# Reordering the attention steps: probability transposes, score matmuls, masking, merging and the mean-of-abs work

A Trainium2 kernel in raw Bass, reviewed for correctness before it was run.

## The reference

~~~python
import numpy as np
import jax
import jax.numpy as jnp
def _softmax(x, axis=-1):
    return jax.nn.softmax(x, axis=axis)
def _gelu(x):
    return jax.nn.gelu(x, approximate=True)
def _silu(x):
    return jax.nn.silu(x)
def _sigmoid(x):
    return jax.nn.sigmoid(x)
def _layernorm(x, axis=-1, eps=1e-05):
    m = jnp.mean(x, axis=axis, keepdims=True)
    v = jnp.var(x, axis=axis, keepdims=True)
    return (x - m) / jnp.sqrt(v + eps)
def _scatter_add(tgt, idx, src, axis=0):
    return tgt.at[idx].add(src)
def _segment_sum(src, seg, n):
    return jax.ops.segment_sum(src, seg, n)
kernel_name = 'mk_seq_preln_d1_jaxref_r8_e4fd31'
def setup_inputs(seed: int=0):
    np.random.seed(seed)
    _w = jnp.asarray
    def _L0_attn_setup():
        import jax, jax.numpy as jnp
        import numpy as np
        HIDDEN = 256
        NUM_HEADS = 16
        HEAD_DIM = 128
        WINDOW = 128
        ROPE_THETA = 10000.0
        B, L = (1, 512)
        def _apply_rotary(x, cos, sin):
            d2 = x.shape[-1] // 2
            x1, x2 = (x[..., :d2], x[..., d2:])
            return jnp.concatenate([x1 * cos - x2 * sin, x2 * cos + x1 * sin], axis=-1)
        key = jax.random.key(seed)
        k0, k1, k2, k3, k4 = jax.random.split(key, 5)
        s = 1.0 / np.sqrt(HIDDEN)
        return {'hidden_states': jax.random.normal(k0, (B, L, HIDDEN), dtype=jnp.float32), 'wq': jax.random.normal(k1, (HIDDEN, NUM_HEADS * HEAD_DIM), dtype=jnp.float32) * s, 'wk': jax.random.normal(k2, (HIDDEN, NUM_HEADS * HEAD_DIM), dtype=jnp.float32) * s, 'wv': jax.random.normal(k3, (HIDDEN, NUM_HEADS * HEAD_DIM), dtype=jnp.float32) * s, 'wo': jax.random.normal(k4, (NUM_HEADS * HEAD_DIM, HIDDEN), dtype=jnp.float32) * s}
    _L0_attn_in = _L0_attn_setup()
    def _L0_ffn_setup():
        import jax, jax.numpy as jnp
        import numpy as np
        EPS = 1e-08
        def _bit_quant(w):
            scale = jnp.maximum(jnp.mean(jnp.abs(w)), EPS)
            w_ternary = jnp.clip(jnp.round(w / scale), -1.0, 1.0)
            return w + jax.lax.stop_gradient(w_ternary - w)
        key = jax.random.key(seed)
        k = jax.random.split(key, 5)
        emb, dff = (256, 1024)
        B, S = (4, 256)
        x = jax.random.normal(k[0], (B, S, emb), dtype=jnp.float32)
        w1 = jax.random.normal(k[1], (dff, emb), dtype=jnp.float32) * 0.02
        b1 = jax.random.normal(k[2], (dff,), dtype=jnp.float32) * 0.02
        w2 = jax.random.normal(k[3], (emb, dff), dtype=jnp.float32) * 0.02
        b2 = jax.random.normal(k[4], (emb,), dtype=jnp.float32) * 0.02
        return {'x': x, 'w1': w1, 'b1': b1, 'w2': w2, 'b2': b2}
    _L0_ffn_in = _L0_ffn_setup()
    _d = {'L0_attn_hidden_states': _L0_attn_in['hidden_states'], 'L0_attn_wq': _L0_attn_in['wq'], 'L0_attn_wk': _L0_attn_in['wk'], 'L0_attn_wv': _L0_attn_in['wv'], 'L0_attn_wo': _L0_attn_in['wo'], 'L0_ffn_w1': _L0_ffn_in['w1'], 'L0_ffn_b1': _L0_ffn_in['b1'], 'L0_ffn_w2': _L0_ffn_in['w2'], 'L0_ffn_b2': _L0_ffn_in['b2']}
    _x0 = _d['L0_attn_hidden_states']
    _d['L0_attn_hidden_states'] = jax.random.normal(jax.random.fold_in(jax.random.key(seed), 1), (1, 1024, 256), dtype=_x0.dtype)
    del _x0
    return _d
def reference(L0_attn_hidden_states, L0_attn_wq, L0_attn_wk, L0_attn_wv, L0_attn_wo, L0_ffn_w1, L0_ffn_b1, L0_ffn_w2, L0_ffn_b2):
    def _L0_attn_ref(hidden_states, wq, wk, wv, wo):
        import jax, jax.numpy as jnp
        import numpy as np
        HIDDEN = 256
        NUM_HEADS = 16
        HEAD_DIM = 128
        WINDOW = 128
        ROPE_THETA = 10000.0
        B, L = (1, 512)
        def _apply_rotary(x, cos, sin):
            d2 = x.shape[-1] // 2
            x1, x2 = (x[..., :d2], x[..., d2:])
            return jnp.concatenate([x1 * cos - x2 * sin, x2 * cos + x1 * sin], axis=-1)
        Bsz, Ln, _ = hidden_states.shape
        dtype = hidden_states.dtype
        scale = HEAD_DIM ** (-0.5)
        def split_heads(x):
            return x.reshape(Bsz, Ln, NUM_HEADS, HEAD_DIM).transpose(0, 2, 1, 3)
        q = split_heads(hidden_states @ wq)
        k = split_heads(hidden_states @ wk)
        v = split_heads(hidden_states @ wv)
        inv_freq = 1.0 / ROPE_THETA ** (jnp.arange(0, HEAD_DIM, 2, dtype=jnp.float32) / HEAD_DIM)
        pos = jnp.arange(Ln, dtype=jnp.float32)
        freqs = pos[:, None] * inv_freq[None, :]
        cos = jnp.cos(freqs).astype(dtype)
        sin = jnp.sin(freqs).astype(dtype)
        q = _apply_rotary(q, cos, sin)
        k = _apply_rotary(k, cos, sin)
        q_pos = jnp.arange(Ln)[:, None]
        k_pos = jnp.arange(Ln)[None, :]
        valid = (k_pos > q_pos - WINDOW) & (k_pos <= q_pos)
        neg = jnp.finfo(dtype).min
        attn = jnp.einsum('bhqd,bhkd->bhqk', q, k) * scale
        attn = jnp.where(valid, attn, neg)
        attn = jax.nn.softmax(attn, axis=-1)
        out = jnp.einsum('bhqk,bhkd->bhqd', attn, v)
        out = out.transpose(0, 2, 1, 3).reshape(Bsz, Ln, NUM_HEADS * HEAD_DIM)
        return out @ wo
    def _L0_ffn_ref(x, w1, b1, w2, b2):
        import jax, jax.numpy as jnp
        import numpy as np
        EPS = 1e-08
        def _bit_quant(w):
            scale = jnp.maximum(jnp.mean(jnp.abs(w)), EPS)
            w_ternary = jnp.clip(jnp.round(w / scale), -1.0, 1.0)
            return w + jax.lax.stop_gradient(w_ternary - w)
        w1q = _bit_quant(w1)
        w2q = _bit_quant(w2)
        h = jnp.einsum('bsd,fd->bsf', x, w1q) + b1
        h = jax.nn.gelu(h, approximate=False)
        return jnp.einsum('bsf,df->bsd', h, w2q) + b2
    x = L0_attn_hidden_states
    x = x + _L0_attn_ref(_layernorm(x, axis=-1), L0_attn_wq, L0_attn_wk, L0_attn_wv, L0_attn_wo)
    x = x + _L0_ffn_ref(_layernorm(x, axis=-1), L0_ffn_w1, L0_ffn_b1, L0_ffn_w2, L0_ffn_b2)
    return x
_drawn_inputs = setup_inputs
def setup_inputs(seed=0):
    import zlib
    import numpy as np
    out = dict(_drawn_inputs(seed))
    spreads = {}
    factors = {'L0_ffn_b1': 42.62, 'L0_ffn_b2': 64.0}
    for name, (base, spread) in spreads.items():
        noise = np.random.default_rng([zlib.crc32(name.encode()), seed]).standard_normal(out[name].shape)
        drawn = base * np.exp(spread * noise) if base else spread * noise
        out[name] = jnp.asarray(drawn.astype(out[name].dtype))
    for name, factor in factors.items():
        out[name] = (out[name] * factor).astype(out[name].dtype)
    return out
~~~

## The kernel before

This version passed the check below.

Parts that the change does not touch are left out, as marked.

~~~python
from contextlib import ExitStack
import concourse.bass as bass
from concourse import mybir
P = 128
ALU = mybir.AluOpType
ACT = mybir.ActivationFunctionType
AX = mybir.AxisListType
F32 = mybir.dt.float32
F32R = mybir.dt.float32r
BIG = 3.4028234663852886e38
def preln_block_kernel(nc, x, wq, wk, wv, wo, w1t, b1, w2t, b2, cos_t, sin_t, in_prev, mask_t, ident, out):
    T, D = x.shape
    HD = P
    HEADS = wq.shape[1] // HD
    PAIRS = HEADS // 2
    NT = T // P
    KD = D // P
    F = w1t.shape[1]
    NF = F // P
    HALF = T // 2
    SCALE = float(HD) ** -0.5
    EPS_LN = 1e-5
    EPS_Q = 1e-8
    NW = D * F
    CHUNKS = 4 * HEADS
    STEPS = 4 * HEADS
    assert T == 1024 and D == 256 and F == 1024
    with ExitStack() as ctx:
        def sb(name, shape, dt=F32):
            return ctx.enter_context(nc.sbuf_tensor(name, shape, dt))
        def bank(name):
            return ctx.enter_context(nc.psum_tensor(name, [P, 512], F32))
        def sem(name):
            return ctx.enter_context(nc.semaphore(name))
# ... lines 35 to 65 left out
        def rot_hi(head, w):
            return gT_hi[:, 2 * (head % 2) + w]
        def rot_lo(head, w):
            return gT_lo[:, 2 * (head % 2) + w]
        def oT_hi(head):
            return gT_hi[:, 4 + head % 4]
        def oT_lo(head):
            return gT_lo[:, 4 + head % 4]
        w1_raw = sb("w1_raw", [P, KD * F])
        w2_raw = sb("w2_raw", [P, NF * D])
# ... lines 76 to 89 left out
        PR = [bank(f"PR{i}") for i in range(2)]
        SC = [bank(f"SC{i}") for i in range(2)]
        PT = bank("PT")
        OT = bank("OT")
        VO = [bank(f"VO{i}") for i in range(2)]
# ... lines 95 to 109 left out
        aggr_done = sem("aggr_done")
        var_ready = sem("var_ready")
        rstd_ready = sem("rstd_ready")
        xn_ready = sem("xn_ready")
        xt_ready = sem("xt_ready")
        xt_hi_done = sem("xt_hi_done")
        xt_lo_done = sem("xt_lo_done")
        qkhi_done = sem("qkhi_done")
        qklo_done = sem("qklo_done")
        vhi_done = sem("vhi_done")
        vlo_done = sem("vlo_done")
        ohi_done = sem("ohi_done")
        olo_done = sem("olo_done")
        proj_done = sem("proj_done")
        cos_done = sem("cos_done")
        sin_done = sem("sin_done")
        rot_done = sem("rot_done")
        rothi_done = sem("rothi_done")
        rotlo_done = sem("rotlo_done")
        scores_done = sem("scores_done")
        merged = sem("merged")
        negmax_done = sem("negmax_done")
        exp_done = sem("exp_done")
        rinv_done = sem("rinv_done")
        scaled = sem("scaled")
        pt_done = sem("pt_done")
        pt_masked = sem("pt_masked")
        pv_done = sem("pv_done")
        othi_done = sem("othi_done")
        otlo_done = sem("otlo_done")
        v_done = sem("v_done")
        v_copied = sem("v_copied")
        wo_done = sem("wo_done")
        wo_added = sem("wo_added")
        abs_done = sem("abs_done")
        mean_done = sem("mean_done")
        mean_read = sem("mean_read")
        thr_done = sem("thr_done")
        below_done = sem("below_done")
        tern_done = sem("tern_done")
        h_done = sem("h_done")
        gelu_done = sem("gelu_done")
        ghi_done = [sem("ghi_dve"), sem("ghi_act")]
        glo_done = sem("glo_done")
        b2_added = sem("b2_added")
        y_done = sem("y_done")
        fin_done = sem("fin_done")
        out_done = sem("out_done")
        LP = STEPS - 8
        def step(n):
            if n < LP:
                return n // 4, n % 4
            s = n - LP
            return 2 * PAIRS - 2 + s // 2 % 2, 2 * (s // 4) + s % 2
        def chunk(m):
            if m < LP:
                return m // 4, m % 4
            s = m - LP
            return 2 * PAIRS - 2 + s // 2 % 2, 2 * (s // 4) + s % 2
        step_of = {step(n): n for n in range(STEPS)}
        chunk_of = {chunk(m): m for m in range(CHUNKS)}
        def fills(n):
            if n >= LP:
                e = 4 * PAIRS
                return ((("v", e - 3),), (("v", e - 2),), (("v", e - 1),), (("o", e - 8),), (("o", e - 7),),
                        (("o", e - 4), ("o", e - 3)), (("o", e - 6),), (("o", e - 5),))[n - LP]
            if n < 2:
                return (("v", n + 2),)
            p, s = n // 8, n % 8
            if s == 7:
                return (("v", 4 * p + 4),)
            if s < 3:
                return (("v", 4 * p + s + 1),) if p > 0 else ()
            return (("o", 4 * p + s - 7),) if p > 0 else ()
        in_banks = [("v", 0), ("v", 1)] + [f for n in range(STEPS) for f in fills(n)]
        in_banks += [("o", 4 * PAIRS - 2), ("o", 4 * PAIRS - 1)]
        o_at = {i: at for at, i in enumerate(i for kind, i in in_banks if kind == "o")}
        def before_in_bank(kind, i):
            at = in_banks.index((kind, i))
            earlier = [f for f in in_banks[:at] if f[1] % 2 == i % 2]
            return earlier[-1] if earlier else None
        def ot_bank(n):
            return VO[n % 2] if 2 <= n <= 5 else OT
        def half_of(c):
            return slice((c // 2) * HALF, (c // 2 + 1) * HALF)
        MEANS_AT = 20
        BELOW_AT = 25
        PIECES = 8
        def piece(k, i):
            w = (w1_raw, w2_raw)[k][:] if i is None else (w1_raw, w2_raw)[k][:, i * 512:(i + 1) * 512]
            d = (w1_sb, w2_sb)[k][:].rearrange("p a b -> p (a b)")[:, i * 512:(i + 1) * 512]
            return w, d
        hb = [PR[0], PR[1], SC[0], SC[1]]
        yb = [VO[0], VO[1], SC[0], SC[1], VO[0], VO[1], PT, OT]
        xt_banks = {(0, 0): SC, (0, 1): SC, (1, 0): PR, (1, 1): [PT, OT]}
        block = ctx.enter_context(nc.Block())
        @block.sync
        def _(sp):
            xv = x.rearrange("(t p) d -> p t d", p=P)
            ov = out.rearrange("(t p) d -> p t d", p=P)
            def load_head(head):
                a = head % 2
                for w, src in ((0, wq), (1, wk)):
                    s = src.rearrange("(k p) n -> p k n", p=P)
                    sp.dma_start(qk_raw[a][:, w], s[:, :, head * HD:(head + 1) * HD]).then_inc(qk_in[a], 16)
            def load_v(pair):
                s = wv.rearrange("(k p) n -> p k n", p=P)
                sp.dma_start(v_raw[:], s[:, :, pair * 2 * HD:(pair + 1) * 2 * HD]).then_inc(v_in, 16)
            def load_o(pair):
                s = wo[pair * 2 * HD:(pair + 1) * 2 * HD, :].rearrange("(a p) n -> p a n", p=P)
                sp.dma_start(o_raw[:], s).then_inc(o_in, 16)
            def load_table(half, table):
                hs = slice(half * HALF, (half + 1) * HALF)
                if table is cos_sb:
                    sp.dma_start(cos_sb[:, hs], cos_t[:, hs]).then_inc(cos_in[half], 16)
                else:
                    for to, fr in ((0, HD // 2), (HD // 2, 0)):
                        sp.dma_start(sin_sb[to:to + HD // 2, hs], sin_t[fr:fr + HD // 2, hs]).then_inc(sin_in[half], 16)
            def load_w12(i):
                if i < 4:
                    fs = slice(i * F // 4, (i + 1) * F // 4)
                    sp.dma_start(w1_raw[:].rearrange("p (k f) -> p k f", k=KD)[:, :, fs],
                                 w1t.rearrange("(k p) f -> p k f", p=P)[:, :, fs]).then_inc(w12_in, 16)
                else:
                    fs = slice((i - 4) * NF // 4, (i - 3) * NF // 4)
                    sp.dma_start(w2_raw[:].rearrange("p (f n) -> p f n", f=NF)[:, fs],
                                 w2t.rearrange("(f p) n -> p f n", p=P)[:, fs]).then_inc(w12_in, 16)
            def swap(m):
                sp.wait_ge(sin_done, m + 1)
                for to, fr in ((0, HD // 2), (HD // 2, 0)):
                    sp.dma_start(swapped[m % 2][to:to + HD // 2, :],
                                 by_sin[m % 2][fr:fr + HD // 2, :]).then_inc(swap_in[m % 2], 16)
            for i in range(2):
                sp.dma_start(xres[:, 2 * i:2 * i + 2], xv[:, 2 * i:2 * i + 2]).then_inc(x_in[i], 16)
            load_head(0)
            sp.dma_start(ident_sb[:], ident).then_inc(ident_in, 16)
            for i in range(2, 4):
                sp.dma_start(xres[:, 2 * i:2 * i + 2], xv[:, 2 * i:2 * i + 2]).then_inc(x_in[i], 16)
            load_table(0, sin_sb)
            load_v(0)
            load_table(0, cos_sb)
            load_table(1, sin_sb)
            load_head(1)
            load_table(1, cos_sb)
            sp.dma_start(in_prev_sb[:], in_prev).then_inc(mask_in, 16)
            sp.dma_start(mask_sb[:].rearrange("p b q -> p (b q)"), mask_t).then_inc(mask_in, 16)
            swap(0)
            swap(1)
            sp.wait_ge(qklo_done, 1)
            load_head(2)
            swap(2)
            swap(3)
            sp.wait_ge(vlo_done, 1)
            load_v(1)
            sp.wait_ge(qklo_done, 2)
            load_head(3)
            load_o(0)
            for n in range(STEPS - 4):
                p, s = n // 8, n % 8
                swap(n + 4)
                if 1 <= n <= 8:
                    load_w12(n - 1)
                if n == 10:
                    sp.dma_start(b1_sb[:], b1).then_inc(bias_in, 16)
                    sp.dma_start(b2_sb[:], b2.rearrange("(a d) -> a d", a=1).broadcast_to([P, D])).then_inc(bias_in, 16)
                if s == 3 and p < PAIRS - 2:
                    sp.wait_ge(qklo_done, 2 * p + 3)
                    load_head(2 * p + 4)
                if s == 7 and p < PAIRS - 2:
                    sp.wait_ge(qklo_done, 2 * p + 4)
                    load_head(2 * p + 5)
                if s == 5 and p < PAIRS - 2:
                    sp.wait_ge(vlo_done, p + 2)
                    load_v(p + 2)
                if s == 1 and p > 0:
                    sp.wait_ge(olo_done, p)
                    load_o(p)
# ... lines 287 to 292 left out
        def _(pe):
            mm = nc.tensor.matmul
            def transpose_x(ln, half):
                banks = xt_banks[ln, half]
                if ln == 0 and half == 1:
                    pe.wait_ge(xt_lo_done, 2)
                if ln == 1 and half == 0:
                    pe.wait_ge(cos_done, CHUNKS)
                if ln == 1 and half == 1:
                    pe.wait_ge(pt_masked, STEPS)
                    pe.wait_ge(otlo_done, STEPS)
                for t in range(4):
                    pe.wait_ge(xn_ready, ln * NT + half * 4 + t + 1)
# ... lines 306 to 313 left out
            def bank_free(kind, i):
                user = before_in_bank(kind, i)
                if user is not None:
                    pe.wait_ge(*((v_copied, user[1] + 1) if user[0] == "v" else (wo_added, o_at[user[1]] + 1)))
            def project(m, split=None):
# ... lines 319 to 325 left out
                for kd in range(KD):
                    if split is not None:
                        pe.wait_ge(xt_lo_done, split + kd + 1)
                    for wt, xt in ((qk_lo[a], xT_hi), (qk_hi[a], xT_lo), (qk_hi[a], xT_hi)):
# ... lines 330 to 377 left out
                    for p_, (q, k) in enumerate(terms):
                        last = mm(SC[n % 2][:, o0:(i + 1) * 256], q[:, t * P:(t + 1) * P], k[:, k0 * P:(t + 1) * P],
                                  start=(p_ == 0), stop=(p_ == 2))
                last.then_inc(scores_done, 1)
            def transpose_probs(n):
                pe.wait_ge(scaled, n + 1)
                if n > 0:
                    pe.wait_ge(pt_masked, n)
                if n == MEANS_AT:
                    pe.wait_ge(mean_read, 2)
                for i in range(2):
                    last = nc.tensor.transpose(PT[:, i * P:(i + 1) * P], probs[n % 2][:, i], ident_sb[:])
                last.then_inc(pt_done, 1)
            def weigh_v(n):
                head, j = step(n)
                a = head % 2
                pe.wait_ge(pt_masked, n + 1)
                pe.wait_ge(v_copied, 4 * (head // 2) + j + 1)
                if n in (2, 3):
                    bank_free("v", n + 2)
                elif n > 0:
                    pe.wait_ge(otlo_done, {4: 3, 5: 4, 6: 2}.get(n, n))
                for i in range(2):
                    t = 2 * j + i
                    b0 = 1 if t == 0 else 0
                    for b in range(b0, 2):
                        last = mm(ot_bank(n)[:, i * P:(i + 1) * P], v_sb[:, t - 1 + b, a * HD:(a + 1) * HD],
                                  probsT[:, i, b], start=(b == b0), stop=(b == 1))
                last.then_inc(pv_done, 1)
            def means_of_abs():
                pe.wait_ge(abs_done, 8)
                pe.wait_ge(pt_masked, MEANS_AT - 1)
                mm(PT[:, 256:264], mean_ones[:], abs_sum[:].rearrange("p k i -> p (k i)"),
                   start=True, stop=True).then_inc(mean_done, 1)
            def fill(n):
                for kind, i in fills(n):
                    (project_v if kind == "v" else project_out)(i)
            def ffn1(k):
                half, f = k // NF, k % NF
                if k == 0:
                    pe.wait_ge(tern_done, 4)
                if k in (2, 3):
                    pe.wait_ge(exp_done, 2 * STEPS)
                if k >= 4:
                    pe.wait_ge(glo_done, k - 3)
                if k in (10, 11):
                    pe.wait_ge(fin_done, k - 7)
                for kd in range(KD):
                    if f == 0:
                        pe.wait_ge(xt_lo_done, (2 + half) * KD + kd + 1)
                    for p_, xt in enumerate((xT_lo, xT_hi)):
                        last = mm(hb[k % 4][:], w1_sb[:, kd, f * P:(f + 1) * P],
                                  xt[:, kd, half * HALF:(half + 1) * HALF],
                                  start=(kd == 0 and p_ == 0), stop=(kd == KD - 1 and p_ == 1))
                last.then_inc(h_done, 1)
            def ffn2(g):
                tiles = (2 * g, 2 * g + 1)
                if g == 0:
                    pe.wait_ge(tern_done, 8)
                    pe.wait_ge(wo_added, 4 * PAIRS)
                if g == 2:
                    pe.wait_ge(fin_done, 2)
                if g == 3:
                    pe.wait_ge(xt_lo_done, 4 * KD)
                for f in range(NF):
                    if g % 2 == 0 or f == NF - 1:
                        pe.wait_ge(glo_done, (g // 2) * NF + f + 1)
                    for t in tiles:
                        for p_, gt in enumerate((gT_lo, gT_hi)):
                            last = mm(yb[t][:, 0:256], gt[:, f, t * P:(t + 1) * P], w2_sb[:, f],
                                      start=(f == 0 and p_ == 0), stop=(f == NF - 1 and p_ == 1))
                        if f == NF - 1:
                            last.then_inc(y_done, 1)
            pe.wait_ge(consts_set, 1)
            keep_warm(VO[0], 13)
            pe.wait_ge(ident_in, 16)
            transpose_x(0, 0)
            keep_warm(VO[0], 7)
            project(0, 0)
            project(1)
            project_v(0)
            project_v(1)
            transpose_x(0, 1)
            project(2, KD)
            for n in range(STEPS):
                scores(n)
                if n == 0:
                    project(3)
                    fill(0)
                if n == MEANS_AT:
                    means_of_abs()
                if n > 0:
                    transpose_probs(n - 1)
                if n + 4 < CHUNKS:
                    project(n + 4)
                if n == STEPS - 1:
                    transpose_x(1, 0)
                if n > 0:
                    fill(n)
                    weigh_v(n - 1)
            ffn1(0)
            ffn1(1)
            transpose_probs(STEPS - 1)
            ffn1(2)
            weigh_v(STEPS - 1)
            ffn1(3)
            project_out(4 * PAIRS - 2)
            ffn1(4)
            project_out(4 * PAIRS - 1)
            for k in range(5, NF):
                ffn1(k)
            ffn2(0)
            transpose_x(1, 1)
            ffn2(1)
            for k in range(NF, 2 * NF):
                ffn1(k)
            ffn2(2)
            ffn2(3)
        @block.scalar
        def _(act):
            copy = nc.scalar.copy
            def xt_hi(ln, half):
                banks = xt_banks[ln, half]
                for kd in range(KD):
                    act.wait_ge(xt_ready, ln * 4 + half * 2 + kd + 1)
                    copy(xT_hi[:, kd, half * HALF:(half + 1) * HALF], banks[kd][:]).then_inc(xt_hi_done, 1)
            def qkhi(head):
                a = head % 2
                act.wait_ge(qk_in[a], 32 * (head // 2 + 1))
                if head >= 2:
                    act.wait_ge(proj_done, 4 * (head - 1))
                copy(qk_hi[a][:], qk_raw[a][:]).then_inc(qkhi_done, 1)
            def vhi(pair):
                act.wait_ge(v_in, 16 * (pair + 1))
                if pair > 0:
                    act.wait_ge(v_done, 4 * pair)
                copy(v_hi[:], v_raw[:]).then_inc(vhi_done, 1)
            def ohi(pair):
                act.wait_ge(o_in, 16 * (pair + 1))
                if pair > 1:
                    act.wait_ge(wo_done, 4 * (pair - 1))
                copy(o_hi[pair % 2][:], o_raw[:]).then_inc(ohi_done, 1)
            def rothi(m):
                head, c = chunk(m)
                act.wait_ge(rot_done, m + 1)
                copy(rot_hi(head, c % 2)[:, half_of(c)], turn[m % 4][:]).then_inc(rothi_done, 1)
            def exps(n):
                act.wait_ge(negmax_done, n + 1)
                for i in range(2):
                    nc.scalar.activation(probs[n % 2][:, i], SC[n % 2][:, i * 256 + P:(i + 1) * 256], ACT.Exp,
                                         bias=negmax[:, n % 2, i:i + 1],
                                         accum_out=rowsum[:, n % 2, i:i + 1]).then_inc(exp_done, 1)
            def scale_probs(n):
                act.wait_ge(rinv_done, n + 1)
                for i in range(2):
                    last = nc.scalar.activation(probs[n % 2][:, i], probs[n % 2][:, i], ACT.Copy,
                                                scale=rinv[:, n % 2, i:i + 1])
                last.then_inc(scaled, 1)
            def copy_v(v):
                c = v % 4
                act.wait_ge(v_done, v + 1)
                copy(v_sb[:, 2 * c:2 * c + 2], VO[v % 2][:].rearrange("p (t n) -> p t n", t=2)).then_inc(v_copied, 1)
            def ot_hi(n):
                head, j = step(n)
                act.wait_ge(pv_done, n + 1)
                copy(oT_hi(head)[:, 2 * j * P:(2 * j + 2) * P], ot_bank(n)[:, 0:256]).then_inc(othi_done, 1)
            def abs_sums(i):
                act.wait_ge(w12_in, 16 * 8)
                raw, dest = piece(i // 4, i % 4)
                nc.scalar.activation(dest, raw, ACT.Abs,
                                     accum_out=abs_sum[:, i // 4, i % 4:i % 4 + 1]).then_inc(abs_done, 1)
            def gelu(k):
                act.wait_ge(h_done, k + 1)
                nc.scalar.activation(hb[k % 4][:], hb[k % 4][:], ACT.Gelu,
                                     bias=b1_sb[:, k % NF:k % NF + 1]).then_inc(gelu_done, 1)
            def ghi(k):
                hs = slice((k // NF) * HALF, (k // NF + 1) * HALF)
# ... lines 555 to 565 left out
            copy_v(1)
            for n in range(STEPS):
                p, s = n // 8, n % 8
                if n >= 2:
                    ot_hi(n - 2)
                if n == STEPS - 1:
                    xt_hi(1, 0)
                exps(n)
                if n == STEPS - 1:
                    ot_hi(n - 1)
                    nc.scalar.preload_act_table(ACT.Gelu)
# ... lines 577 to 583 left out
                if n + 3 < CHUNKS:
                    rothi(n + 3)
                if s == 1 and p < PAIRS - 1:
                    qkhi(2 * p + 2)
                if s == 3 and p < PAIRS - 1:
                    vhi(p + 1)
                if s == (4 if p == PAIRS - 2 else 5) and p < PAIRS - 1:
                    qkhi(2 * p + 3)
                if s == 7 and p < PAIRS - 1:
                    ohi(p)
                if s == 2 and p == PAIRS - 1:
                    ohi(p)
                if 10 <= n < 18:
                    abs_sums(n - 10)
            act.wait_ge(bias_in, 32)
            for k in range(2 * NF):
                gelu(k)
                if k == 1:
                    ot_hi(STEPS - 1)
                if k % 2 == 1:
                    ghi(k)
# ... lines 605 to 607 left out
        def _(dve):
# ... lines 609 to 634 left out
            def times_table(dest, m, table):
                c = chunk(m)[1]
                if c % 2 == 0:
                    return nc.vector.scalar_tensor_tensor(dest[:], PR[m % 2][:], SCALE, table[:, half_of(c)],
                                                          ALU.mult, ALU.mult)
                return tt(dest[:], PR[m % 2][:], table[:, half_of(c)], ALU.mult)
            def times_sin(m):
                dve.wait_ge(proj_done, m + 1)
# ... lines 643 to 653 left out
            def rotlo(m):
                head, c = chunk(m)
                dve.wait_ge(rothi_done, m + 1)
                tt(rot_lo(head, c % 2)[:, half_of(c)], turn[m % 4][:], rot_hi(head, c % 2)[:, half_of(c)].bitcast(F32),
                   ALU.subtract).then_inc(rotlo_done, 1)
            def merge(n):
                j = step(n)[1]
                dve.wait_ge(scores_done, n + 1)
# ... lines 662 to 671 left out
            def inverse_sum(n):
                dve.wait_ge(exp_done, 2 * n + 2)
                nc.vector.reciprocal(rinv[:, n % 2], rowsum[:, n % 2]).then_inc(rinv_done, 1)
            def mask_pt(n):
                dve.wait_ge(pt_done, n + 1)
                if n > 0:
                    dve.wait_ge(pv_done, n)
                tt(probsT[:], PT[:, 0:256].rearrange("p (i q) -> p i q", i=2).unsqueeze(2).broadcast_to([P, 2, 2, P]),
                   mask_sb[:].unsqueeze(1).broadcast_to([P, 2, 2, P]), ALU.mult).then_inc(pt_masked, 1)
            def ot_lo(n):
                head, j = step(n)
                dve.wait_ge(othi_done, n + 1)
                ts = slice(2 * j * P, (2 * j + 2) * P)
                tt(oT_lo(head)[:, ts], ot_bank(n)[:, 0:256], oT_hi(head)[:, ts].bitcast(F32), ALU.subtract).then_inc(otlo_done, 1)
            def add_out(w):
                c = w % 4
                dve.wait_ge(wo_done, o_at[w] + 1)
                ts = slice(2 * c, 2 * c + 2)
                tt(xres[:, ts], VO[w % 2][:].rearrange("p (t d) -> p t d", t=2), xres[:, ts], ALU.add).then_inc(wo_added, 1)
            def mean_sums():
                dve.wait_ge(mean_done, 1)
                for k in range(2):
                    nc.vector.tensor_reduce(mean_abs[:, k:k + 1], PT[:, 256 + 4 * k:260 + 4 * k], AX.X,
                                            ALU.add).then_inc(mean_read, 1)
            def thresholds():
                dve.wait_ge(mean_read, 2)
                nc.vector.tensor_scalar(thr[:, :, 0], mean_abs[:], EPS_Q, 0.5, ALU.max, ALU.mult)
                nc.vector.tensor_scalar(thr[:, :, 1], mean_abs[:], EPS_Q, -0.5, ALU.max, ALU.mult).then_inc(thr_done, 1)
            def ternary(i):
                raw, dest = piece(i // 4, i % 4)
                dve.wait_ge(below_done, i + 1)
                if i == 0:
                    dve.wait_ge(thr_done, 1)
                nc.vector.scalar_tensor_tensor(dest, raw, thr[:, i // 4, 0:1], dest.bitcast(F32), ALU.is_gt,
                                               ALU.subtract).then_inc(tern_done, 1)
            def ghi(k):
                hs = slice((k // NF) * HALF, (k // NF + 1) * HALF)
                dve.wait_ge(gelu_done, k + 1)
                nc.vector.tensor_copy(gT_hi[:, k % NF, hs], hb[k % 4][:]).then_inc(ghi_done[0], 1)
            def glo(k):
                hs = slice((k // NF) * HALF, (k // NF + 1) * HALF)
                dve.wait_ge(ghi_done[k % 2], k // 2 + 1)
                tt(gT_lo[:, k % NF, hs], hb[k % 4][:], gT_hi[:, k % NF, hs].bitcast(F32),
                   ALU.subtract).then_inc(glo_done, 1)
            def finish(t):
                dve.wait_ge(b2_added, t + 1)
                dve.wait_ge(y_done, t + 1)
                tt(final[:, t], yb[t][:, 0:256], xres[:, t], ALU.add).then_inc(fin_done, 1)
            nc.vector.memset(mean_ones[:], 1.0 / NW)
            nc.vector.memset(minus_half[:], -0.5).then_inc(consts_set, 1)
            for t in range(4):
                tile_stats(0, t)
            moments(0, 0)
            normalise(0, 0)
            tile_stats(0, 4)
            tile_stats(0, 5)
            xt_lo(0, 0)
            tile_stats(0, 6)
            tile_stats(0, 7)
            moments(0, 1)
            dve.wait_ge(sin_in[0], 32)
            times_sin(0)
            dve.wait_ge(cos_in[0], 16)
            times_cos(0)
            times_sin(1)
            times_cos(1)
            normalise(0, 1)
            rotate(0)
            rotate(1)
            xt_lo(0, 1)
            rotlo(0)
            rotlo(1)
            dve.wait_ge(nothing_set, 1)
            dve.wait_ge(mask_in, 32)
            nc.vector.copy_predicated(no_prev[:], in_prev_sb[:], nothing[:]).then_inc(no_prev_set, 1)
            dve.wait_ge(sin_in[1], 32)
            times_sin(2)
            dve.wait_ge(cos_in[1], 16)
            times_cos(2)
            dve.wait_ge(no_prev_set, 1)
            for n in range(STEPS):
                if n == STEPS - 2:
                    add_out(4 * PAIRS - 3)
                    tile_stats(1, 2)
                    tile_stats(1, 3)
                    moments(1, 0)
                if n == STEPS - 1:
                    ot_lo(n - 2)
                merge(n)
                if n > 0:
                    mask_pt(n - 1)
                if n == MEANS_AT:
                    mean_sums()
                if 1 < n < STEPS - 1:
                    ot_lo(n - 2)
                if n == 0:
                    times_sin(3)
                    times_cos(3)
                if n == STEPS - 2:
                    normalise(1, 0)
                if n + 4 < CHUNKS:
                    times_sin(n + 4)
                inverse_sum(n)
                if n + 4 < CHUNKS:
                    times_cos(n + 4)
                if n <= LP + 4:
                    for kind, w in fills(n - 1):
                        if kind == "o" and n > 0:
                            add_out(w)
                if n == LP + 4:
                    add_out(4 * PAIRS - 7)
                if n == STEPS - 3:
                    add_out(4 * PAIRS - 4)
                    tile_stats(1, 0)
                    tile_stats(1, 1)
                if n == STEPS - 2:
                    add_out(4 * PAIRS - 6)
                if n == MEANS_AT:
                    thresholds()
                i = (n - BELOW_AT - 1) // 2
                if n > BELOW_AT and (n - BELOW_AT) % 2 == 1 and i < PIECES:
                    ternary(i)
            xt_lo(1, 0)
            add_out(4 * PAIRS - 5)
            ot_lo(STEPS - 2)
            mask_pt(STEPS - 1)
            ghi(0)
            glo(0)
            ot_lo(STEPS - 1)
            glo(1)
            add_out(4 * PAIRS - 2)
            ghi(2)
            glo(2)
            glo(3)
            tile_stats(1, 4)
            tile_stats(1, 5)
            add_out(4 * PAIRS - 1)
            tile_stats(1, 6)
            tile_stats(1, 7)
            moments(1, 1)
            ghi(4)
            glo(4)
            normalise(1, 1)
            glo(5)
            ghi(6)
            glo(6)
            glo(7)
            xt_lo(1, 1)
            for t in range(4):
                finish(t)
            for k in range(NF, 2 * NF, 2):
                ghi(k)
                glo(k)
                glo(k + 1)
            for t in range(4, NT):
                finish(t)
        @block.gpsimd
        def _(pool):
            tt = nc.gpsimd.tensor_tensor
            def rsqrt(ln, half):
                hs = slice(half * 4, half * 4 + 4)
                pool.wait_ge(var_ready, 2 * ln + half + 1)
                tt(rstd[:, hs], var_eps[:, hs], minus_half[:, hs], ALU.pow).then_inc(rstd_ready, 1)
            def qklo(head):
                a = head % 2
                pool.wait_ge(qkhi_done, head + 1)
                tt(qk_lo[a][:], qk_raw[a][:], qk_hi[a][:].bitcast(F32), ALU.subtract).then_inc(qklo_done, 1)
            def vlo(pair):
                pool.wait_ge(vhi_done, pair + 1)
                tt(v_lo[:], v_raw[:], v_hi[:].bitcast(F32), ALU.subtract).then_inc(vlo_done, 1)
            def olo(pair):
                pool.wait_ge(ohi_done, pair + 1)
                tt(o_lo[pair % 2][:], o_raw[:], o_hi[pair % 2][:].bitcast(F32), ALU.subtract).then_inc(olo_done, 1)
            def rotate(m):
                pool.wait_ge(swap_in[m % 2], 32 * (m // 2 + 1))
                pool.wait_ge(cos_done, m + 1)
                tt(turn[m % 4][:], turn[m % 4][:], swapped[m % 2][:], ALU.add).then_inc(rot_done, 1)
            def rotlo(m):
                head, c = chunk(m)
# ... lines 851 to 869 left out
            pool.wait_ge(rotlo_done, 2)
            for n in range(STEPS - 2):
                p, s = n // 8, n % 8
                rotlo(n + 2)
                if n + 3 < CHUNKS:
                    rotate(n + 3)
                if s == 2 and p < PAIRS - 1:
                    qklo(2 * p + 2)
                if s == 4 and p < PAIRS - 1:
                    vlo(p + 1)
                if s == (5 if p == PAIRS - 2 else 6) and p < PAIRS - 1:
                    qklo(2 * p + 3)
                if s == 0 and p > 0:
                    olo(p - 1)
                if s == 3 and p == PAIRS - 1:
                    olo(p)
                if n >= BELOW_AT and (n - BELOW_AT) % 2 == 0 and (n - BELOW_AT) // 2 < PIECES:
                    below((n - BELOW_AT) // 2)
            rsqrt(1, 0)
# ... lines 889 to 895 left out
def tables(T, HD):
# ... lines 897 to 903 left out
    mask_t = np.concatenate([prev.T, ~prev.T], 1)
    return {"cos_t": np.concatenate([c, c], 0), "sin_t": np.concatenate([-s, s], 0),
            "in_prev": prev.astype(np.int32), "mask_t": mask_t.astype(np.float32), "ident": np.eye(HD, dtype=np.float32)}
def kernel(L0_attn_hidden_states, L0_attn_wq, L0_attn_wk, L0_attn_wv, L0_attn_wo, L0_ffn_w1, L0_ffn_b1, L0_ffn_w2,
# ... lines 908 to 917 left out
    args = {k: nc.dram_tensor(f"in_{k}", v.shape, mybir.dt.from_np(v.dtype), kind="ExternalInput").ap()
            for k, v in arrays.items()}
    out = nc.dram_tensor("out_y", x[0].shape, F32, kind="ExternalOutput").ap()
    preln_block_kernel(nc, out=out, **args)
    r = run(nc, [{f"in_{k}": v for k, v in arrays.items()}], core_ids=[0])
    return r.results[0]["out_y"].reshape(x.shape)
~~~

## The change

In the steady steps 8 to 60 the tensor engine transposes the previous step's probabilities before it computes the new scores, and the vector engine masks the previous transpose before it merges the new scores. This starts the chain from masked probabilities to the value matmul earlier in each step. The small matmul for the mean absolute weight, and the reduction that reads it, move to the head of step 20 so that they still fit around the transpose. The first steps and the last three keep the old order.

~~~diff
--- before.py
+++ after.py
@@ -191,8 +191,10 @@
         def ot_bank(n):
             return VO[n % 2] if 2 <= n <= 5 else OT
         def half_of(c):
             return slice((c // 2) * HALF, (c // 2 + 1) * HALF)
+        def turned_first(n):
+            return 8 <= n < STEPS - 3
         MEANS_AT = 20
         BELOW_AT = 25
         PIECES = 8
         def piece(k, i):
@@ -459,15 +461,17 @@
             project_v(1)
             transpose_x(0, 1)
             project(2, KD)
             for n in range(STEPS):
+                if n == MEANS_AT:
+                    means_of_abs()
+                if turned_first(n):
+                    transpose_probs(n - 1)
                 scores(n)
                 if n == 0:
                     project(3)
                     fill(0)
-                if n == MEANS_AT:
-                    means_of_abs()
-                if n > 0:
+                if n > 0 and not turned_first(n):
                     transpose_probs(n - 1)
                 if n + 4 < CHUNKS:
                     project(n + 4)
                 if n == STEPS - 1:
@@ -756,13 +760,15 @@
                     tile_stats(1, 3)
                     moments(1, 0)
                 if n == STEPS - 1:
                     ot_lo(n - 2)
-                merge(n)
-                if n > 0:
-                    mask_pt(n - 1)
                 if n == MEANS_AT:
                     mean_sums()
+                if turned_first(n):
+                    mask_pt(n - 1)
+                merge(n)
+                if n > 0 and not turned_first(n):
+                    mask_pt(n - 1)
                 if 1 < n < STEPS - 1:
                     ot_lo(n - 2)
                 if n == 0:
                     times_sin(3)
~~~

## The check

The check is the build for the chip, then a run in the instruction-level simulator with its race detector on. The run must end, and the outputs must be finite and agree with the reference within bounds. The ways it can end:

A. it passes
B. a data race: two accesses to the same memory (SBUF, PSUM or DRAM) that nothing orders, a PSUM bank conflict among them
C. a semaphore race: a wait that different increments can meet, or an increment or clear that is not ordered with a wait and can change what the wait sees
D. deadlock or hang: instructions wait on each other for ever, whether the build finds the cycle, the simulator stops, or the run times out
E. NaN or inf turns up in an output or on the way
F. wrong values: finite, but they differ from the reference by more than the check allows
G. a read of memory that was never written or still holds another tile's data, or an access out of bounds
H. the build refuses the kernel: no space, an operand or instruction that the hardware rules do not allow, or a check of the builder such as low-precision accumulation
I. the chip stops the program with an error

## The review, before the run

With HEADS = 16, STEPS and CHUNKS are 64 and LP is 56. `turned_first(n)` is true for n = 8..60.

**Counts.** `transpose_probs(n - 1)` still runs once for each n = 1..63, plus once after the loop. `mask_pt` follows the same predicate on the vector engine, so `pt_done` and `pt_masked` stay in step at 7→8 and 60→61. `mean_done` rises to 1 and `mean_read` to 2, as before.

**Deadlock.** At step n, PE now needs `scaled >= n` before `scores(n)`.
- That value comes from `scale_probs(n-1)`. Its call site is left out, but no `scale_probs(63)` follows the ACT loop, so step n-1 must issue its own.
- It needs `inverse_sum(n-1)`, which is in DVE step n-1.
- `mask_pt(n-1)` needs `pv_done >= n-1`, from `weigh_v(n-2)` in PE step n-1. That needs `ot_lo(n-3)`, in DVE step n-1.
- `project(n+4)`, the fills and `add_out` look only to earlier steps, or to PE work ahead of `weigh_v` in the same step.

No cycle is found.

**probs[n % 2].** `exps(n)` rewrites the buffer that `transpose_probs(n-2)` read. `exps(n)` follows `merge(n)`, which follows `scores(n)`, which follows that transpose in PE order. This holds in both orders and at both transitions.

**probsT and PT[:, 0:256].** `mask_pt(n)` waits `pv_done >= n` and `transpose_probs(n)` waits `pt_masked >= n`. Both are unchanged and sufficient.

**SC, negmax, rowsum, rinv, rotated heads, v_sb.** `times_sin`, `times_cos` and `inverse_sum` still come after `merge(n)`, and the fills keep their place before `weigh_v`. No ordering is lost there.

**Bank PT around MEANS_AT = 20.** This place deserves the least trust. The bank holds the transposes in columns 0:256 and the means in 256:264.

In the old order PE issued `means_of_abs()` and then `transpose_probs(19)`. DVE ran `mask_pt(19)`, which waits `pt_done >= 20`, and only then `mean_sums()`. Transpose 19 was therefore complete before DVE read the means. Transpose 20 was held by `if n == MEANS_AT: pe.wait_ge(mean_read, 2)`.

In the new order PE at step 20 issues `means_of_abs()`, `transpose_probs(19)`, `scores(20)`. DVE issues `mean_sums()`, `mask_pt(19)`, `merge(20)`. The argument of the transpose is 19, so its waits are `scaled >= 20` and `pt_masked >= 19`; the `n == MEANS_AT` test is false.
- `scaled >= 20` follows from `inverse_sum(19)`, which comes before `mean_sums` in DVE order.
- `pt_masked >= 19` is `mask_pt(18)`, also earlier.
- `mean_sums` waits only for `mean_done >= 1`, which PE raises just before the transpose.

So nothing places the two `tensor_reduce` reads of `PT[:, 256 + 4 * k:260 + 4 * k]` before or after the PE writes of `PT[:, 0:256]`. The `mean_read` wait now guards transpose 20, one step too late.

The columns are disjoint, but the bank and partitions are the same. The Trainium skill's page "PSUM — Partial Sum Buffer" says that a PE write and a VectorE read on one bank and quadrant collide even at disjoint columns, and that the hardware does not arbitrate. The kernel follows this rule elsewhere: `means_of_abs` waits `pt_masked, MEANS_AT - 1` although its columns are not those that `mask_pt` reads.

The overlap is also likely in time. After `inverse_sum(19)`, ACT needs two short activations to release the transpose, while DVE runs `times_cos(23)` and then reaches `mean_sums`.

**Numerics.** The arithmetic is untouched. The means matmul uses `start=True` and nothing accumulates across it in PT. If the conflict were not reported, the values would probably be right. Shapes, dtypes and allocations do not change.

A repair is either to wait `mean_read >= 2` in `transpose_probs(MEANS_AT - 1)`, or to run `mean_sums()` after `mask_pt(19)`.

Chances: A 13%, B 79%, C 1%, D 3%, E 1%, F 1%, G 1%, H 0.5%, I 0.5%.

Forecast: B.

## The result

The version failed with a data race.

~~~text
PsumBankConflict: PSUM bank conflict (core 0): DVE READ(PT) and the earlier PE WRITE(PT) both use PSUM bank 4, partitions 0-31, and nothing orders them: the earlier instruction is PE instruction #616 and engine DVE is only synchronized with PE instructions through #614. Two engines may not access one 2048-byte PSUM bank within the same 32-partition quadrant at the same time, reads included and whether or not their bytes overlap (here partitions 0-127 on PE and 0-127 on DVE): the bank is one single-ported RAM per partition and the hardware does not arbitrate. On trn2 the NEFF runs to completion and NRT reports TRAINIUM_NC_ERROR_TYPE_PSUM_COLLISION (NRT_EXEC_COMPLETED_WITH_ERR, code 1004), a colliding read can return corrupted data and a colliding Activation or DVE write is mostly dropped; measured for every pairing of a PE write, an Activation read or write and a DVE read or write in one block, clean across quadrants and across banks. Order the two with a semaphore wait, or put them on different banks. (neuron-cc's scheduler fences such pairs, in a pass concourse does not run; Tile serializes the accesses to each PSUM bank.)
Prior Instruction I-1166 :  PE Matmult out=[dt.float32@PT_set+128:[[512, 128], [1, 128]]] in=[dt.float32@ident_sb_set:[[128, 128], [1, 128]], dt.float32@probs1_set+128:[[256, 128], [1, 128]]] start_tensor_calc=True stop_tensor_calc=True is_transpose=True tile_size=(128, 128) tile_position=(0, 0)  update:S[pt_done]++1
Current Instruction I-4475 : DVE TensorReduce wait:S[mean_done]>=1 out=[dt.float32@mean_abs_set:[[2, 128], [1, 1]]] in=[dt.float32@PT_set+256:[[512, 128], [1, 4]]] op=AluOpType.add axis=AxisListType.X  update:S[mean_read]++1
~~~

## The repair

A later version passed the same check. Against the failing version:

~~~diff
--- before.py
+++ after.py
@@ -755,22 +755,22 @@
             dve.wait_ge(no_prev_set, 1)
             for n in range(STEPS):
                 if n == STEPS - 2:
                     add_out(4 * PAIRS - 3)
                     tile_stats(1, 2)
                     tile_stats(1, 3)
                     moments(1, 0)
                 if n == STEPS - 1:
                     ot_lo(n - 2)
+                if turned_first(n):
+                    mask_pt(n - 1)
                 if n == MEANS_AT:
                     mean_sums()
-                if turned_first(n):
-                    mask_pt(n - 1)
                 merge(n)
                 if n > 0 and not turned_first(n):
                     mask_pt(n - 1)
                 if 1 < n < STEPS - 1:
                     ot_lo(n - 2)
                 if n == 0:
                     times_sin(3)
                     times_cos(3)
                 if n == STEPS - 2:
~~~

## Why

**The fault.** Bank PT holds two things at step 20. Columns 0:256 take the two probability transposes, and columns 256:264 take the result of `means_of_abs`.

On PE the order at step 20 is `means_of_abs()`, then `transpose_probs(19)`. That relative order is the same as before the change; only `scores(20)` moved behind both.

On DVE the order changed. It was `merge(20)`, `mask_pt(19)`, `mean_sums()`. It became `mean_sums()`, `mask_pt(19)`, `merge(20)`.

`mask_pt(19)` begins with `dve.wait_ge(pt_done, n + 1)`, that is `pt_done >= 20`. In the old order this wait stood ahead of the reads of the means, so both writes of transpose 19 were complete when DVE read PT. In the new order the reads come first, and their own wait is `dve.wait_ge(mean_done, 1)`. PE raises `mean_done` just before it goes on to the transpose.

Nothing holds the transpose back until the reads are done. `transpose_probs(19)` waits for two things:
- `scaled >= 20`, which depends on `inverse_sum(19)`. DVE issues that in step 19, before `mean_sums()`.
- `pt_masked >= 19`, which is `mask_pt(18)`, also before `mean_sums()`.

The wait that protects the means is `if n == MEANS_AT: pe.wait_ge(mean_read, 2)`. It tests the argument of the transpose, so it guards transpose 20, which PE issues in step 21.

**The message.** The prior instruction writes `PT_set+128` from `probs1_set+128` and increments `pt_done`, so it is the second transpose of an odd step. Transpose 17 was already consumed by `mask_pt(17)`, and transpose 21 follows the guarded transpose 20, so the odd step is 19. The current instruction is the `TensorReduce` of `PT_set+256` that waits `mean_done>=1`, which is the `k = 0` reduction of `mean_sums`.

PE #616 is the second transpose and DVE is synchronized through #614. With the first transpose as #615, #614 fits the means matmul that raised `mean_done`. The columns are disjoint, but the checker judges by bank and quadrant.

**The repair.** It moves the two lines `if turned_first(n):` and `mask_pt(n - 1)` ahead of `if n == MEANS_AT:`. DVE then waits for `pt_done >= 20` before `mean_sums()`, so transpose 19 is ordered before the reads. The old `mean_read` wait orders transpose 20 after them. The PE writes to bank PT around the reads are then ordered with them.

This is a real ordering through an existing semaphore, and it does more than quiet the check. The turned order of transposes, scores, masking and merging stays, as does the earlier `means_of_abs()` on PE. Since that version passed, none of these alone was the fault.

Moving the `mean_read` wait to transpose 19 (`n == MEANS_AT - 1`) would also order the pair by the code; not run.

**Not settled.** The report shows that nothing orders the two accesses. It does not show that they would overlap in time on hardware. It names the second transpose only; by the code the first is equally unordered, as is the `k = 1` reduction.

## On a chip

Yes, if the two accesses overlap: the skill page on PSUM says a TensorE write and a VectorE read in one bank and quadrant collide even at disjoint columns, the run ends with status 1004, and the read mostly gets wrong data. Here that could corrupt `mean_abs` and, through it, the ternary thresholds. Whether they would meet in time was not run.

## The review in hindsight

The review chose the right letter and the right pair. The deciding step was to put the argument 19 into the waits: "the `n == MEANS_AT` test is false". It then followed `scaled >= 20` and `pt_masked >= 19` back to DVE work that precedes `mean_sums()`. That showed neither side waits for the other, and that the `mean_read` guard is "one step too late". The second repair it offered, `mean_sums()` after `mask_pt(19)`, is the order of the version that passed.

One sentence needs a limit: "If the conflict were not reported, the values would probably be right." That can hold for a model that ignores bank collisions, or where the two accesses do not meet in time. The PSUM page it had cited says colliding reads mostly return wrong data. The remark that overlap is "likely in time" rests on no timing shown.

## What to carry to other kernels

When instructions on one engine are reordered, list every wait that stood ahead of a moved access and ask which accesses relied on it without naming it; here `mean_sums` relied on the `pt_done` wait inside `mask_pt`. Put numbers into guards tied to one trip, because a guard on step N does not cover step N-1. For PSUM accesses by two engines, check order by bank and 32-partition quadrant, since disjoint columns of one bank give no protection between engines.
